# A change to a kernel

A Trainium2 kernel in raw Bass. Each change is traced through the code before it is run; then its result is given, and at the end why.

## The inputs

From the reference program:

~~~python
kernel_name = 'mk_hybrid_d1_jaxref_r8_3c020f'
~~~

The reference program's inputs, by name, type and shape:

~~~text
L0_attn_a_hidden_states: float32 [4, 512, 128]
L0_attn_a_rms1_w: float32 [128]
L0_attn_a_rms2_w: float32 [128]
L0_attn_a_in_proj_w: float32 [128, 512]
L0_attn_a_conv_w: float32 [256, 1, 4]
L0_attn_a_conv_b: float32 [256]
L0_attn_a_x_proj_w: float32 [256, 96]
L0_attn_a_dt_proj_w: float32 [64, 256]
L0_attn_a_dt_proj_b: float32 [256]
L0_attn_a_A_log: float32 [256, 16]
L0_attn_a_D_skip: float32 [256]
L0_attn_a_out_proj_w: float32 [256, 128]
L0_attn_a_router_w: float32 [128, 8]
L0_attn_a_Wg: float32 [8, 128, 512]
L0_attn_a_Wu: float32 [8, 128, 512]
L0_attn_a_Wd: float32 [8, 512, 128]
L0_attn_b_W_dq: float32 [64, 128]
L0_attn_b_W_uq: float32 [128, 64]
L0_attn_b_W_dkv: float32 [64, 128]
L0_attn_b_W_uk: float32 [128, 64]
L0_attn_b_W_uv: float32 [128, 64]
L0_attn_b_W_o: float32 [128, 128]
L0_ffn_w_gate: int32 [384, 128]
L0_ffn_w_up: int32 [384, 128]
L0_ffn_w_down: int32 [128, 384]
~~~

## The kernel

This version passes the check below. Parts that the changes do not touch are left out, as marked.

~~~python
from contextlib import ExitStack
import concourse.bass as bass
from concourse import mybir
F32 = mybir.dt.float32
BF16 = mybir.dt.bfloat16
F32R = mybir.dt.float32r
I32 = mybir.dt.int32
U32 = mybir.dt.uint32
ALU = mybir.AluOpType
ACT = mybir.ActivationFunctionType
AX = mybir.AxisListType.X
P = 128
# ... lines 13 to 21 left out
def build(nc, x_in, rms1_w, rms2_w, in_proj_w, conv_w, conv_b, x_proj_w, dt_proj_w, dt_proj_b,
          A_log, D_skip, out_proj_w, router_w, Wg, Wu, Wd, W_dq, W_uq, W_dkv, W_uk, W_uv, W_o,
          w_gate, w_up, w_down, out):
    NB, L, D = x_in.shape
    NT = NB * L // P
    TB = L // P
    DI = in_proj_w.shape[1] // 2
    CT = DI // P
    NS = A_log.shape[1]
    DC = conv_w.shape[2]
    RK = dt_proj_w.shape[0]
    NE, _, FF = Wg.shape
    FT = FF // P
    HID = w_gate.shape[0]
    HT = HID // P
    QL, KVL = W_dq.shape[0], W_dkv.shape[0]
    NH, HS = 16, D // 16
# ... lines 39 to 47 left out
    with ctx:
        def sb(name, shape, dt=F32):
            return ctx.enter_context(nc.sbuf_tensor(name, shape, dt))
        def sem(name):
            return ctx.enter_context(nc.semaphore(name))
        ps = ctx.enter_context(nc.psum_tensor("ps", [P, 8, 512], F32))
        def bank(k, n=1):
            return ps[:, k, :] if n == 1 else ps[:, k:k + n, :]
        x = sb("x", [P, NT, D])
        with nc.sbuf_tensor("r_rounded", [P, NB, L], F32R) as r_rounded:
# ... lines 58 to 62 left out
        with nc.sbuf_tensor("xT_rounded", [P, 2, L], F32R) as xT_rounded:
# ... lines 64 to 75 left out
        wdT = sb("wdT", [P, HT, D])
# ... lines 77 to 86 left out
        SPARE = 32
        HIDDEN_AT = 32 * 1024 - SPARE
        LATE_AT = HIDDEN_AT + 2 * HT * L
        ARENA = LATE_AT + LATE
# ... lines 91 to 97 stand in the diff
        at = [0]
        def carve(shape, dt=F32):
            n = 1
# ... lines 101 to 141 left out
        RING, STATES, SUMS, BS = 3, 3, 4, 3
# ... lines 143 to 183 left out
        slotu = scr[:, 128:128 + 2 * 2 * TH].bitcast(U32).rearrange("p (h k t) -> p h k t", h=2, k=2)
        ebt = scr[:, 256:256 + 2 * NBLK].bitcast(I32).rearrange("p (h b) -> p h b", h=2)
        ebk = scr[:, 320:320 + 2 * NBLK].rearrange("p (h b) -> p h b", h=2)
# ... lines 187 to 194 stand in the diff
        assert at[0] <= 2 * DI
        nm = carve([2, TB, 2, NH // 2])
        nr = carve([2, TB, 2, NH // 2])
        m3 = carve([2, 2, TB, 2, 3, NH // 4], BF16)
        qq = carve([SL, NH // 2, L], BF16)
        assert at[0] >= moe_from
        rows_at = at[0]
        qp = carve([2, 3, L], BF16)
# ... lines 203 to 208 left out
        kz = carve([SL, 2, NH // 2, L], BF16)
        vv = carve([NB, TB, NH, 32])
        fsg = carve([2, L])
        assert at[0] <= HIDDEN_AT
        at[0] = HIDDEN_AT
        fhh = carve([2, HT, L])
        assert at[0] == LATE_AT
        pt = carve([2, 4, L])
        ot = carve([4, L])
        mrow = carve([2, L], BF16)
# ... lines 219 to 224 stand in the diff
        yb = carve([YR, D])
        assert at[0] <= rows_at
        at[0] = rows_at
# ... lines 228 to 241 left out
        def kslot(b):
            return (SL - 1 - b) % SL
# ... lines 244 to 273 left out
        s_ones = [sem(f"ones_placed{b}") for b in range(SL)]
        s_vpad = sem("value_padding_ready")
        s_rows = sem("one_and_zero_rows_ready")
        s_kz = sem("key_rows_cleared")
# ... lines 278 to 315 left out
        s_u2 = sem("up_done")
# ... lines 317 to 323 left out
        s_cb = sem("expert_outputs_added")
        s_dst = sem("block_targets_ready")
        s_xr = sem("residual_added")
# ... lines 327 to 333 left out
        s_fh = sem("ffn_hidden_ready")
# ... lines 335 to 344 left out
        s_qk = [[sem(f"{w}_rows_placed{b}") for w in "qk"] for b in range(NB)]
# ... lines 346 to 355 left out
        s_pv = sem("pv_done")
# ... lines 357 to 361 left out
        def wait(eng, s, n):
            if not isinstance(n, int) or n > 0:
                eng.wait_ge(s, n)
        def tiles(b):
            return slice(TB * b, TB * b + TB)
        max_rows = bank(7).bitcast(BF16)[0:6 * (NH // 4), 0:L]
# ... lines 368 to 374 stand in the diff
            return slice(2 * TB * h, 2 * TB * h + 2 * TB)
        def state_of(b, n):
            return b * NS + n
# ... lines 378 to 382 left out
        for g in range(NST):
            if g - SUM_LAG in on_pool:
                sums.append(g - SUM_LAG)
            if g in on_dve:
                sums.append(g)
# ... lines 388 to 402 left out
        def turn(rows, cols=P):
            turn.n += 1
            k = [turn.n - 1 - g.start for g in PREPS if g.start < turn.n <= g.stop][0]
            return ps[0:rows, 7, k * P:k * P + cols]
        turn.n = 0
        PREPS = [slice(0, 4), slice(4, 8), slice(8, 11), slice(11, 14), slice(14, 15), slice(15, 17)]
        prep = []
        for src, dst in ((0, wgT), (1, wuT), (2, None)):
            for t in range(HT):
                cs = slice(t * P, t * P + P)
                prep.append((turn(P), wflt[:, src, cs], ident[:], True,
# ... lines 414 to 423 left out
        NPREP = len(prep)
        turns = (((0, 0, 0), (0, 2, P)), ((1, 0, 0), (1, 2, P)), ((0, 1, 0), (1, 1, 2 * P)), ((0, 3, 0),), ((1, 3, 0),))
        TURNS = len(turns)
# ... lines 427 to 434 stand in the diff
                (5, 0): [("tile", 3, 1), ("f_add", 2)], (5, 1): [("tile", 3, 2), ("f_down", 3), ("f_add", 3)]}
        steps, later, use = [], [], []
        for a in range(NB * PAIRS + HP + LAG):
            b, j = divmod(a, PAIRS)
            for n in range(1, NB):
                if a == max(0, PAIRS * n - 10):
                    later += [("norm", n), None, ("normalise", n), ("turn", n), ("qk", n, 0), ("qk", n, 1), ("vals", n)]
            turn_n = 0
            for i in range(2):
                c = 2 * (a - HP - LAG) + i
                unit = 0 <= c < NB * UNITS
                for part in PATTERN[i]:
                    if part == "maxima":
                        if b < NB:
                            steps.append(("maxima", b, j, turn_n))
                        turn_n += 1
                    elif part in (0, 1):
# ... lines 452 to 459 stand in the diff
                                if o < NB - 1:
                                    later += [("f_norm", 1, o), ("f_normalise", 1, o), ("f_turn", 1, o)]
                    elif part == "use":
                        steps += use
                        use = []
                    elif later:
                        short = later.pop(0)
                        if short:
                            steps.append(short)
                            if short[0] in uses:
                                use = [(uses[short[0]],) + short[1:]]
                steps += ramp.get((a, i), [])
# ... lines 472 to 478 stand in the diff
                  6: [("rank",)], 7: [("slots",)], 8: [("add_r", 0)], 9: [("add_r", 1)], 10: [("add_r", 2)],
                  11: [("add_r", 3), ("prep", 0)], 12: [("prep", 1)], 13: [("prep", 2)], 14: [("prep", 3)],
                  15: [("prep", 4)], 16: [("prep", 5)],
                  1: [("h2turn", 0), ("targets", 0)], 22: [("targets", 1)],
                  27: [("combine", 0), ("f_norm", 0, 0)], 28: [("f_normalise", 0, 0)], 29: [("f_turn", 0, 0), ("f_low", 0, 0)],
                  30: [("combine", 1), ("f_norm", 0, 1)], 31: [("f_normalise", 0, 1)], 33: [("f_turn", 0, 1), ("f_low", 0, 1)],
# ... lines 485 to 491 stand in the diff
            items.append(("block", i))
            if i in tile_after:
                items.append(("tile",) + tile_after[i])
        NITEM = len(items)
        left = [part for short in later if short
                for part in ([short, ("f_low",) + short[1:]] if short[0] == "f_turn" else [short])]
        before = [("o_turn", last, 0), ("o_turn", last, 1)] + left
# ... lines 499 to 501 left out
        last_ffn = before + [event for events in in_ffn.values() for event in events]
        LOAD_1, X_FROM = 15, 7
        def item(*what):
            return items.index(what)
        def tile_number(p, b, f):
            return (p * NB + b - 2) * HT + f
        assert PREPS[-1].stop == NPREP
        def attend(parts, events):
            for name, *args in events:
                if name in parts:
                    parts[name](*args)
        @block.sync
        def _(sp):
            for b in range(NB):
                sp.dma_start(x[:, tiles(b), :], xd[b]).then_inc(s_x[b], 16)
            sp.wait_ge(s_w, 16 * len(loads))
# ... lines 518 to 523 left out
            ):
                sp.dma_start(dst, src).then_inc(s_aw, 16)
            sp.dma_start(wde[:, :, :].rearrange("p e (t d) -> p e t d", t=FT),
                         Wd.rearrange("e (t p) d -> p e t d", p=P)).then_inc(s_wd, 16)
            sp.wait_ge(s_zr, 1)
            for h in range(2):
                sp.dma_start(moe_rows[h].rearrange("(p q) d -> p q d", p=P),
                             blank).then_inc(s_zf, 16)
            sp.wait_ge(s_cv, NB)
            sp.wait_ge(s_cd, NB)
            sp.wait_ge(s_dtp, CT * NB)
            sp.dma_start(wgu[:, :, 0, :], Wg.rearrange("e p f -> p e f")).then_inc(s_wg, 16)
            sp.dma_start(wgu[:, :, 1, :], Wu.rearrange("e p f -> p e f")).then_inc(s_wu, 16)
            def load_blocks(h):
                sp.wait_ge(s_op, NB)
                sp.wait_ge(s_sc[h], 16 * 2 * TH)
                for q in range(len(CH) - 1):
                    sp.dma_start(xg[h][:, CH[q]:CH[q + 1], :],
                                 moe_rows[h][CH[q] * P:CH[q + 1] * P, :].rearrange("(b p) d -> p b d", p=P)
                                 ).then_inc(s_xg[h][q], 16)
            def load_outputs(b):
                h, c = divmod(b, HB)
                for k in range(YR):
                    sp.wait_ge(s_yst[k], 16 * len([i for i in range(NBLK * (h + 1)) if i % YR == k]))
                sp.dma_start(got[b], moe_out[h][2 * c * L:2 * (c + 1) * L, :].rearrange(
                    "(j p k) d -> p j k d", p=P, k=2)).then_inc(s_ga[b], 16)
            load_blocks(0)
            load_blocks(1)
            def place_ones(b):
# ... lines 553 to 574 stand in the diff
                    sp.wait_ge(s_s2, 2 * UNITS * (b - SL + 1))
                if w == 0 and b:
                    if b < SL:
                        place_ones(b)
                    place_zeros(b)
                sp.wait_ge(s_qh, 2 * b + w + 1)
                place(b, w, (0,))
            def place_rest(b, w):
                sp.wait_ge(s_qp, 2 * (2 * b + w) + 2)
# ... lines 584 to 588 left out
            parts = dict(qk=place_first, qk_rest=place_rest)
            for i in range(2 * NBLK):
                attend(parts, in_moe.get(i, []))
            load_outputs(2)
            load_outputs(3)
            attend(parts, steps)
            for b in range(NB):
                sp.wait_ge(s_fa, NB + b + 1)
                sp.dma_start(od[b], x[:, tiles(b), :]).then_inc(s_out, 16)
            sp.wait_ge(s_out, 16 * NB)
        @block.gpsimd
        def _(pool):
# ... lines 601 to 658 left out
            for h in range(HB):
                pool.wait_ge(s_dl, HB * h + 1)
                G.tensor_tensor(dx[:, :, 0:L], delta[:, :, 0:L], xc[:, :, 0:L], ALU.mult).then_inc(s_dx, 1)
                for c in range(HB):
                    cs = slice(c * L, c * L + L)
                    pool.wait_ge(s_dx, HB * h + c + 1)
                    for n in range(NS):
# ... lines 666 to 669 left out
                        wait(pool, s_scan, CT * (g - RING + 1))
                        G.tensor_tensor(dBx[:, g % RING, :, :], dx[:, :, cs],
                                        bs[:, g % BS, :].unsqueeze(1).to_broadcast([P, CT, L]),
                                        ALU.mult).then_inc(s_dbx, 1)
                        if c == 0 and n == NS - 4:
                            pool.wait_ge(s_dl, HB * h + HB)
                            G.tensor_tensor(dx[:, :, L:HL], delta[:, :, L:HL], xc[:, :, L:HL], ALU.mult).then_inc(s_dx, 1)
                        p = g - POOL_LAG
                        if p in on_pool:
# ... lines 679 to 681 left out
                            k = sums.index(p)
                            wait(pool, s_ys, k - SUMS + 1)
                            G.tensor_tensor(hC[:, k % SUMS, :, :], hst[:, p % STATES, :, :],
                                            cp[:, :].unsqueeze(1).to_broadcast([P, CT, L]),
                                            ALU.mult).then_inc(s_hp, 1)
# ... lines 687 to 690 left out
            def clear_keys(b):
                G.memset(kz[:, kslot(b), :, :, :].rearrange("p r j l -> p (r j l)").bitcast(F32), 0.0).then_inc(s_kz, 1)
            def clear_values(b):
                v1 = vv[:, b].rearrange("p t h w -> p (t h) w")
                ch.link(G.memset(v1, 0.0))
                G.memset(v1[:, :, HS:HS + 1], 1.0).then_inc(s_vpad, 1)
            pool.wait_ge(s_op, NB)
            G.memset(onesr[:, :], 1.0)
            G.memset(zeror[:, :], 0.0).then_inc(s_rows, 1)
# ... lines 700 to 702 left out
                pool.wait_ge(s_yn, b * TB + qt + 1)
                G.tensor_tensor(x[:, TB * b + qt, :], x[:, TB * b + qt, :], yn[:, qt, :], ALU.add).then_inc(s_ya, 1)
            def split_qk(b, w):
# ... lines 706 to 712 stand in the diff
            def split_max(b, q):
                k, n = b % 2, 2 * b + q
                pool.wait_ge(s_mx, (2 * b + q + 1) * HP * TURNS)
                wait(pool, s_mt, n - 3)
                js = slice(HP * q, HP * q + HP)
                src, rest = nm[:, k, :, :, js], nr[:, k, :, :, js]
                first, second, third = (m3[:, k, q, :, :, c, :] for c in range(3))
                ch.link(G.tensor_copy(first, src))
                ch.link(G.tensor_tensor(rest, src, first, ALU.subtract))
                ch.link(G.tensor_copy(second, rest))
                G.tensor_tensor(third, rest, second, ALU.subtract).then_inc(s_m3, 1)
            parts = dict(norm=norm, f_norm=lambda p, b: norm(b), qk_rest=split_qk, split_max=split_max,
                         o_add=add_output)
            for i in range(2 * NBLK):
# ... lines 727 to 732 left out
                if i == 18:
                    pool.wait_ge(s_wpc, NPREP)
                    clear_keys(0)
                if 20 <= i < 20 + NB - 1:
                    clear_values(i - 20)
                attend(parts, in_moe.get(i, []))
# ... lines 739 to 750 stand in the diff
            ch = Chain(act, s_ach)
            for dst, src in loads:
                act.dma_start(dst, src).then_inc(s_w, 16)
            S.preload_act_table(ACT.Exp)
            act.wait_ge(s_w, 16 * len(loads))
            S.activation(aneg[:, :, :], aneg[:, :, :], ACT.Exp).then_inc(s_aexp, 1)
            def mamba_input(h, c, k):
                act.wait_ge(s_tr, HB * h + c + 1)
                S.activation(mamba_in(h, c), bank(k), ACT.Copy, scale=w1c[:, 0:1]).then_inc(s_xT, 1)
            for c in range(HB):
                mamba_input(0, c, c)
            def moe_input(b):
                act.wait_ge(s_tr2, b + 1)
                S.activation(h2T[:, b, :], bank((4, 5, 7, 7)[b]), ACT.Copy, scale=w2c[:, 0:1]).then_inc(s_h2T, 1)
            def logits(h):
                act.wait_ge(s_rt, h + 1)
                S.copy(wtok[:, tiles_of(h), :],
                       ps[:, 7 * h, 0:2 * TB * NE].rearrange("p (t e) -> p t e", e=NE)).then_inc(s_rx, 1)
            def router_exp(h):
                act.wait_ge(s_rs2, h + 1)
                S.activation(wtok[:, tiles_of(h), :], wtok[:, tiles_of(h), :], ACT.Exp).then_inc(s_re, 1)
            for h in range(HB):
                if h:
                    act.wait_ge(s_op, HB * h)
                for c in range(HB):
                    b = HB * h + c
                    banks = ((2, 3, 4, 5), (6, 7, 0, 1))[c]
                    for e in range(CT):
                        act.wait_ge(s_ip, 4 * b + e + 1)
                        S.copy(xip[:, c, e, 4:4 + L], bank(banks[e])).then_inc(s_xi, 1)
                    for e in range(CT):
                        act.wait_ge(s_ip, 4 * b + 2 + e + 1)
                        S.activation(zs[:, e, c * L:c * L + L], bank(banks[2 + e]), ACT.Silu).then_inc(s_zs, 1)
# ... lines 784 to 798 left out
                for c in range(HB):
                    b = HB * h + c
                    act.wait_ge(s_pj, b + 1)
                    S.copy(dts[0:RK, c, :], ps[0:RK, (4, 0)[c], :]).then_inc(s_dts, 1)
# ... lines 803 to 805 left out
                for c in range(HB):
# ... lines 807 to 809 left out
                    S.activation(u[:, c, :, :], u[:, c, :, :], ACT.Ln, bias=1.0).then_inc(s_u, 1)
                def copy_b(g):
                    act.wait_ge(s_bps, g + 1)
                    wait(act, s_dbx, g - BS + 1)
                    S.copy(bs[:, g % BS, :], bank(4 + g % 2)).then_inc(s_bs, 1)
                def copy_c(g):
                    act.wait_ge(s_cps, g + 1)
                    wait(act, s_hp, pool_count(g) - 1)
                    S.copy(cp[:, :], bank(2 + g % 2)).then_inc(s_cp, 1)
                def decay(g, n, c, e):
                    wait(act, s_scan, CT * (g - 1) + e + 1)
                    S.activation(bank(6 + e), delta[:, e, c * L:c * L + L], ACT.Exp,
# ... lines 822 to 835 left out
            def prep_copies(q):
                act.wait_ge(s_wp, PREPS[q].stop)
                for n, (src, _, _, _, dst, _) in list(enumerate(prep))[PREPS[q]]:
                    if n in (NPREP - 2, NPREP - 6):
                        S.activation(dst.rearrange("p (r d j) -> p j r d", r=2, d=HS),
                                     src.rearrange("p (j r d) -> p j r d", r=2, d=HS), ACT.Copy,
                                     scale=QS if n == NPREP - 2 else 1.0).then_inc(s_wpc, 1)
# ... lines 843 to 848 stand in the diff
                S.copy(xA[:, 0:L], bank(7)).then_inc(s_axT, 1)
# ... lines 850 to 856 stand in the diff
                act.wait_ge(s_vpad, b + 1)
                S.copy(vv[:, b, :, :, 0:HS], bank(7).rearrange("p (t h d) -> p t h d", t=TB, d=HS)).then_inc(s_vv, 1)
            def place_max(b, q):
                n = 2 * b + q
                act.wait_ge(s_mt, n + 1)
                if b:
                    act.wait_ge(s_mp[b - 1][q], 32)
# ... lines 864 to 877 stand in the diff
                    b, n = c // UNITS, c // TB
                    act.wait_ge(s_pv, c + 1)
                    wait(act, s_ott, b * TB)
                    S.copy(ot[:, n % 4, :], bank(6)).then_inc(s_ot, 1)
            def f_turn(p, b):
                act.wait_ge(s_ft, p * NB + b + 1)
                S.copy(ffn_input(p, b)[0], bank(7)).then_inc(s_fxT, 1)
            parts = dict(f_turn=f_turn, turn=turn, qk=first_part, vals=vals, place_max=place_max, scores=exps, values=outputs,
                         h2turn=lambda c: moe_input(HB + c), route=lambda: logits(1), top_a=lambda: router_exp(1), prep=prep_copies)
            def tile_silu(n):
                act.wait_ge(s_fg, n + 1)
                wait(act, s_fh, n - 1)
                S.activation(fsg[:, n % 2, :], bank(n % 2), ACT.Silu, scale=DQ).then_inc(s_fs, 1)
            def ramp_tile(b, f):
                tile_silu(tile_number(0, b, f))
                if (b, f) == (NB - 1, HT - 1):
                    S.preload_act_table(ACT.Exp)
            parts["tile"] = ramp_tile
            def block_input(i):
                act.wait_ge(s_xt, i + 1)
                if i > 1:
                    act.wait_ge(s_u2, item("block", i - 2) + 1)
                S.activation(xh[:, i % 2, :], ps[:, 5, 0:P], ACT.Copy,
                             scale=w2c[:, 0:1]).then_inc(s_xh, 1)
            def block_weights(i):
# ... lines 903 to 905 left out
                expert = S.value_load(ebt[0:1, h, k:k + 1], min_val=0, max_val=NE - 1)
# ... lines 907 to 910 left out
                if i > 1:
                    act.wait_ge(s_u2, item("block", i - 2) + 1)
                S.copy(wst[:, i % 2, :, :].rearrange("p g f -> p (g f)"),
# ... lines 914 to 918 left out
            for m, what in enumerate(items):
                act.wait_ge(s_g, m + 1)
                wait(act, s_hm, m - 1)
                S.activation(sg[:, m % 2, :], bank(m % 2), ACT.Silu,
                             scale=1.0 if what[0] == "block" else DQ).then_inc(s_sg, 1)
                if what[0] == "block":
                    i = what[1]
                    if i + 2 < 2 * NBLK:
# ... lines 927 to 932 stand in the diff
                for f in range(HT):
                    tile_silu(tile_number(1, b, f))
                    attend(parts, in_ffn.get((b, f), []))
        @block.vector
        def _(dve):
# ... lines 938 to 940 left out
            def moments(src, b, n=TB):
                t0 = TB * b
                for j in range(n):
                    last = V.bn_stats(stats[:, t0 + j, :], src[:, t0 + j, :])
# ... lines 945 to 952 left out
            def normalise(dst, src, t, rcol):
                return V.tensor_scalar(dst, src, mv[:, t, 0:1], rcol, ALU.subtract, ALU.mult)
# ... lines 955 to 999 left out
            def top_b(h):
                sl = tiles_of(h)
                dve.wait_ge(s_re, h + 1)
                wait(dve, s_rk, h)
# ... lines 1004 to 1043 left out
            for h in range(HB):
                for c in range(HB):
# ... lines 1046 to 1048 left out
                    V.tensor_scalar(acc, xip[:, c, 1, 1:1 + L], convw[:, 1, 0:1], None, ALU.mult).then_inc(s_cc, 1)
                    for k in range(1, DC):
                        dve.wait_ge(s_cc, (DC - 1) * b + k)
                        V.scalar_tensor_tensor(acc, xip[:, c, 1, 1 + k:1 + k + L], convw[:, 1, k:k + 1], acc,
                                               ALU.mult, ALU.add).then_inc(s_cd if k == DC - 1 else s_cc, 1)
                if h:
                    top_a(h - 1)
                for c in range(HB):
                    b = HB * h + c
                    cs = slice(c * L, c * L + L)
                    rows = slice(RK, RK + 2 * NS)
                    src = ps[rows, (4, 0)[c], :]
# ... lines 1061 to 1068 left out
                for c in range(HB):
# ... lines 1070 to 1074 left out
                    V.scalar_tensor_tensor(u[:, c, :, :], v[:, c, :, :], -1.0, v[:, c, :, :],
                                           ALU.mult, ALU.min).then_inc(s_v, 1)
# ... lines 1077 to 1085 left out
                def scan(g, e):
# ... lines 1087 to 1094 left out
                    V.tensor_tensor_scan(hst[:, g % STATES, e, :], bank(6 + e), dBx[:, g % RING, e, :], 0.0,
                                         ALU.mult, ALU.add).then_inc(s_scan, 1)
                def weigh(g):
# ... lines 1098 to 1102 left out
                    wait(dve, s_ys, k - SUMS + 1)
                    V.tensor_tensor(hC[:, k % SUMS, :, :], hst[:, g % STATES, :, :],
                                    bank(2 + g % 2).unsqueeze(1).to_broadcast([P, CT, L]), ALU.mult).then_inc(s_hc, 1)
                def gate(c):
                    dve.wait_ge(s_ys, state_of(HB * h + c, NS))
                    cs = slice(c * L, c * L + L)
                    V.tensor_tensor(zs[:, :, cs], bank(0, 2), zs[:, :, cs], ALU.mult).then_inc(s_yg, 1)
# ... lines 1110 to 1149 left out
            def add_r(b):
                V.tensor_tensor(x[:, tiles(b), :], x[:, tiles(b), :], r[:, tiles(b), :], ALU.add).then_inc(s_xr, 1)
            def combine(b):
                h, c = divmod(b, HB)
                dve.wait_ge(s_ga[b], 16)
                dve.wait_ge(s_xr, b + 1)
                for k in range(2):
# ... lines 1157 to 1160 left out
                    if k:
                        last.then_inc(s_cb, 1)
                        dve.wait_ge(s_cb, b + 1)
# ... lines 1164 to 1193 left out
            def f_low(p, b):
                dve.wait_ge(s_fxT, p * NB + b + 1)
                high, low = ffn_input(p, b)
                V.tensor_tensor(low, bank(7), high.bitcast(F32), ALU.subtract).then_inc(s_fxl, 1)
            def rest_part(b, w):
                dve.wait_ge(s_qh, 2 * b + w + 1)
                wait(dve, s_qp, 2 * (2 * b + w - 2) + 2)
                V.tensor_tensor(qr[:, w, :], bank(7), qp[:, w, 0, :], ALU.subtract).then_inc(s_qr, 1)
            def maxima(b, j, n):
# ... lines 1203 to 1206 left out
                wait(dve, s_mx, m - 1)
# ... lines 1208 to 1214 left out
            def finish(b, qt):
# ... lines 1216 to 1218 left out
                V.reciprocal(rs[:, qt, :], o[:, :, HS]).then_inc(s_rs, 1)
                dve.wait_ge(s_rs, n)
                wait(dve, s_ya, n - TB)
                V.tensor_tensor(yn[:, qt, :].rearrange("p (h d) -> p h d", d=HS), o[:, :, 0:HS],
                                rs[:, qt, :].unsqueeze(2).to_broadcast([P, NH, HS]), ALU.mult).then_inc(s_yn, 1)
            parts = dict(norm=norm, normalise=normalise_block, f_norm=f_norm, f_normalise=f_normalise, f_low=f_low, qk_rest=rest_part,
                         maxima=maxima, o_add=finish, h2norm=lambda: h2_norm(1, asked_h2), top_a=lambda: top_a(1),
                         top_b=lambda: top_b(1), slots=lambda: find_slots(1, rank_bank(1)), add_r=add_r, combine=combine,
                         targets=targets)
            def block_out(i):
                dve.wait_ge(s_dn, i + 1)
                wait(dve, s_yst[i % YR], 16 * (i // YR))
                V.tensor_copy(yb[:, i % YR, :], ps[:, 6, 0:D]).then_inc(s_yb, 1)
            def hid(p, b, f):
                n = tile_number(p, b, f)
                dve.wait_ge(s_fs, n + 1)
# ... lines 1235 to 1241 stand in the diff
                q = p * NB + b
                dve.wait_ge(s_fd, q + 1)
                V.scalar_tensor_tensor(x[:, tiles(b), :], bank(down_bank(p, b)).rearrange("p (j d) -> p j d", j=TB),
                                       DQ * DQ, x[:, tiles(b), :], ALU.mult, ALU.add).then_inc(s_fa, 1)
            parts.update(f_add=lambda b: add(0, b), tile=lambda b, f: hid(0, b, f))
            for m, what in enumerate(items):
                dve.wait_ge(s_sg, m + 1)
                dve.wait_ge(s_u2, m + 1)
                if what[0] == "block":
                    i = what[1]
                    wait(dve, s_dn, i - 1)
                    V.tensor_tensor(hs[:, i % 2, :], sg[:, m % 2, :], bank(2 + m % 2), ALU.mult).then_inc(s_hm, 1)
                    if i:
                        block_out(i - 1)
                    attend(parts, in_moe.get(i, []))
                else:
                    b, f = what[1:]
                    wait(dve, s_fd, b)
                    V.tensor_tensor(fh0[:, f, :], sg[:, m % 2, :], bank(2 + m % 2), ALU.mult).then_inc(s_hm, 1)
            block_out(2 * NBLK - 1)
            attend(parts, steps)
            attend(parts, before)
            for b in range(NB):
                for f in range(HT):
# ... lines 1266 to 1271 left out
        def _(pe):
# ... lines 1273 to 1283 left out
            def prepare(q):
                pe.wait_ge(s_wflt, 1)
                pe.wait_ge(s_aw, 16 * 9)
                wait(pe, s_wpc, PREPS[q].start)
# ... lines 1288 to 1312 left out
            for h in range(HB):
# ... lines 1314 to 1359 left out
                def spread_b(g):
                    n, c = g % NS, g // NS % HB
                    wait(pe, s_bs, g - 1)
                    mm(bank(4 + g % 2), row(n), bc3[0:96, c * L:c * L + L]).then_inc(s_bps, 1)
                def spread_c(g):
# ... lines 1365 to 1367 left out
                    else:
                        wait(pe, s_hc, dve_count(g - 2))
# ... lines 1370 to 1373 left out
                def ysum(g):
# ... lines 1375 to 1378 left out
                    src = hC[:, sums.index(g) % SUMS, :, :]
# ... lines 1380 to 1395 left out
                wait(pe, s_sl, h)
# ... lines 1397 to 1415 left out
            def turn_last(c):
                pe.wait_ge(s_r, NB)
                wait(pe, s_h2T, HB + c)
# ... lines 1419 to 1422 left out
            def block_turn(i):
# ... lines 1424 to 1427 left out
                wait(pe, s_xh, i)
                T.transpose(ps[:, 5, 0:P], xg[h][:, k, 0:D], ident[:]).then_inc(s_xt, 1)
            def gate_up(i):
# ... lines 1431 to 1433 left out
                wait(pe, s_sg, m - 1)
# ... lines 1435 to 1438 left out
                wait(pe, s_hm, m - 1)
# ... lines 1440 to 1442 left out
                last.then_inc(s_u2, 1)
            def down(i, e):
                pe.wait_ge(s_hm, item("block", i) + 1)
                wait(pe, s_yb, i)
                for f in range(FT):
                    last = mm(ps[:, 6, 0:D], hs[:, i % 2, f * P:f * P + P],
# ... lines 1449 to 1456 left out
            def turn(b):
                pe.wait_ge(s_an, b + 1)
                bank7((s_axT,), (b + 1,))
                for j in range(TB):
                    last = T.transpose(ps[:, 7, j * P:j * P + P], nb[:, b % 2, j, :], ident[:])
# ... lines 1462 to 1466 left out
            def vals(b):
                bank7((s_vv,), (b + 1,))
                for j in range(TB):
                    last = mm(ps[:, 7, j * P:j * P + P], xA[:, j * P:j * P + P], vx[:])
                last.then_inc(s_av, 1)
# ... lines 1472 to 1478 stand in the diff
                m = (b * PAIRS + j) * TURNS + n
                wait(pe, s_mx, m - 1)
                for r, qt, col in turns[n]:
                    w = (qt + 1) * P
                    last = mm(ps[:, 4 + m % 2, col:col + w], qq[:, b % SL, j, qt * P:qt * P + P],
                              kz[:, kslot(b), r, j, 0:w])
# ... lines 1485 to 1493 left out
            def scores(c, q):
                b, u, kt = c // UNITS, c // TB % 4, c % TB
                if c == q == 0:
                    pe.wait_ge(s_fh, tile_number(0, NB - 1, HT - 1) + 1)
                if c % (UNITS // 2) == 0 and q == 0:
                    pe.wait_ge(s_mp[b][u // 2], 32)
                wait(pe, s_ex, 2 * (c - 1) + q + 1)
                for r in range(2):
                    mm(ps[:, 2 * q + r, kt * P:L], kz[:, kslot(b), r, 2 * u + q, kt * P:kt * P + P],
                       qq[:, b % SL, 2 * u + q, kt * P:L], stop=False)
                for r in range(2):
                    last = mm(ps[:, 2 * q + r, kt * P:kt * P + P], identb[:], kmask[:], start=False)
                last.then_inc(s_s2, 1)
            def values(c):
                b, u, kt = c // UNITS, c // TB % 4, c % TB
                pe.wait_ge(s_ex, 2 * c + 2)
                if c == 0:
                    pe.wait_ge(s_fa, NB)
                if kt == 0:
# ... lines 1513 to 1519 stand in the diff
                if o_bank(b, qt) == 7:
                    bank7((s_yn,), (b * TB + qt + 1,))
                elif qt > 1:
                    pe.wait_ge(s_yn, b * TB + qt - 1)
                for u in range(4):
                    last = T.transpose(ps[:, o_bank(b, qt), u * P:u * P + P], ot[:, u, qt * P:qt * P + P], ident[:])
                last.then_inc(s_ott, 1)
            def f_turn(p, b):
                pe.wait_ge(s_fn, p * NB + b + 1)
                bank7((s_fxl,), (p * NB + b + 1,))
                for j in range(TB):
                    last = T.transpose(ps[:, 7, j * P:j * P + P], nb[:, b % 2, j, :], ident[:])
                last.then_inc(s_ft, 1)
            parts = dict(f_turn=f_turn, turn=turn, qk=qk, vals=vals, maxima=maxima, place_max=place_max, scores=scores,
                         values=values, o_turn=finish, h2turn=turn_last, route=lambda: router(1), rank=rank_last, prep=prepare)
# ... lines 1535 to 1538 left out
            def two_parts(o, w, f, p, b):
                high, low = ffn_input(p, b)
                mm(o, w[:, f * P:f * P + P], high, stop=False)
                return mm(o, w[:, f * P:f * P + P], low, start=False)
            def moe_tile(b, f):
                m = item("tile", b, f)
                pe.wait_ge(s_fxl, b + 1)
                wait(pe, s_sg, m - 1)
                two_parts(bank(m % 2), wgT, f, 0, b).then_inc(s_g, 1)
                wait(pe, s_hm, m - 1)
                two_parts(bank(2 + m % 2), wuT, f, 0, b).then_inc(s_u2, 1)
            def ffn_tile(p, b, f):
                n = tile_number(p, b, f)
                pe.wait_ge(s_fxl, p * NB + b + 1)
                wait(pe, s_fh, n - 1)
                two_parts(bank(n % 2), wgT, f, p, b).then_inc(s_fg, 1)
                two_parts(bank(2 + n % 2), wuT, f, p, b).then_inc(s_fu, 1)
            def ffn_down(p, b):
                q = p * NB + b
                if p == 0 and b < 2:
                    pe.wait_ge(s_hm, item("tile", b, HT - 1) + 1)
                    bank7((s_fa,), (b + 1,))
                    src, o = fh0, 7
                else:
                    pe.wait_ge(s_fh, tile_number(p, b, HT - 1) + 1)
# ... lines 1564 to 1570 stand in the diff
                                  wdT[:, f, :], start=(f == 0), stop=(f == HT - 1))
                last.then_inc(s_fd, 1)
            parts.update(f_down=lambda b: ffn_down(0, b), tile=lambda b, f: ffn_tile(0, b, f))
            expert = []
            for what in items:
# ... lines 1576 to 1582 left out
                expert.append(T.value_load(ebt[0:1, h, k:k + 1], min_val=0, max_val=NE - 1))
# ... lines 1584 to 1588 left out
                attend(parts, in_moe.get(i, []))
            down(2 * NBLK - 1, expert[-1])
            pe.wait_ge(s_hm, NITEM)
            attend(parts, steps)
            attend(parts, before)
# ... lines 1594 to 1606 left out
def kernel(**inputs):
# ... lines 1608 to 1613 left out
    for name in _INS:
        a = _np.ascontiguousarray(inputs[name])
        arrays[f"in_{name}"] = a
        args.append(nc.dram_tensor(f"in_{name}", a.shape, _mybir.dt.from_np(a.dtype), kind="ExternalInput").ap())
# ... lines 1618 to 1621 left out
~~~

## The check

Each version is built for the chip and then run in the instruction-level simulator with its race detector on. The run must end, and the outputs must be finite and agree with the reference within bounds. A version can fail by a data race, a semaphore race, a deadlock, NaN or inf, wrong values, a read of memory that it has not written, or a refusal by the build. The simulator fills memory that was never written with NaN and refuses most reads of bytes that still belong to an earlier tile.

## Change 1, to the kernel above

~~~diff
--- before.py
+++ after.py
@@ -91,7 +91,9 @@
         H2T_AT, XE_AT = 4112, LATE_AT + 13 * L
         with (nc.sbuf_tensor("below_h2T", [P, H2T_AT], F32),
               nc.sbuf_tensor("h2T_rounded", [P, NB, L], F32R) as h2T_rounded,
-              nc.sbuf_tensor("below_xE", [P, XE_AT - H2T_AT - NB * L], F32),
+              nc.sbuf_tensor("below_hidden", [P, HIDDEN_AT - H2T_AT - NB * L], F32),
+              nc.sbuf_tensor("hidden_rounded", [P, NB, L], F32R) as hidden_rounded,
+              nc.sbuf_tensor("below_xE", [P, XE_AT - HIDDEN_AT - NB * L], F32),
               nc.sbuf_tensor("xE_rounded", [P, L], F32R) as xE_rounded):
             pass
         arena = sb("arena", [P, ARENA])
@@ -187,8 +189,7 @@
         target = scr[:, 384:384 + 2 * NBLK].bitcast(U32).rearrange("p (h b) -> p h b", h=2)
         second = scr[:, 448:448 + NBLK]
         at[0] = 0
-        QR = 7 * HS
-        MR = QR + 3
+        QR = 7
         SL = 3
         onesr = carve([L], BF16)
         zeror = carve([L], BF16)
@@ -219,6 +220,7 @@
         assert at[0] == XE_AT
         xE = carve([L])
         junk = carve([2, L])
+        pts = (pt[:, 0], pt[:, 1], r[:, :, :].rearrange("p (g k) d -> p g (k d)", g=4))
         fh0 = vv[:, NB - 1].rearrange("p t h w -> p (t h w)")[:, 0:HT * L].rearrange("p (f l) -> p f l", f=HT)
         at[0] = moe_from
         xh = carve([2, P])
@@ -368,7 +370,9 @@
         def ffn_input(p, b):
             high = ((xT_rounded[:, 0, :], xT_rounded[:, 1, :], xE_rounded[:, :], xT_rounded[:, 0, :])[b] if p
                     else h2T_rounded[:, b, :])
-            return high, r_rounded[:, b, :]
+            return high, (hidden_rounded if p else r_rounded)[:, b, :]
+        def hidden(p, b):
+            return pt[:, b % 2, 0:HT, :] if p else fhh[:, b % 2, :, :]
         def o_bank(b, qt):
             return 6 if b == NB - 1 and qt % 2 else 7
         def tiles_of(h):
@@ -427,8 +431,8 @@
         PAIRS, UNITS, LAG = NH // 2, (NH // 4) * TB, 2
         HP = PAIRS // 2
         uses = {"qk": "qk_rest", "o_turn": "o_add", "f_turn": "f_low"}
-        PATTERN = (("maxima", 0, "use", "maxima", 1, "maxima", "values", "short"),
-                   (0, "use", "maxima", 1, "maxima", "values", "short"))
+        PATTERN = (("maxima", 0, "use", "maxima", 1, "values", "maxima", "short"),
+                   (0, "use", "maxima", 1, "maxima", "short"))
         ramp = {(1, 1): [("combine", 2), ("f_norm", 0, 2)], (2, 0): [("f_normalise", 0, 2), ("f_turn", 0, 2)],
                 (2, 1): [("f_low", 0, 2), ("combine", 3), ("f_norm", 0, 3)], (3, 0): [("tile", 2, 0), ("f_normalise", 0, 3)],
                 (3, 1): [("tile", 2, 1), ("f_turn", 0, 3)], (4, 0): [("f_low", 0, 3), ("tile", 2, 2)], (4, 1): [("tile", 3, 0), ("f_down", 2)],
@@ -452,8 +456,8 @@
                         if unit:
                             steps.append(("scores", c, part))
                     elif part == "values":
-                        if 0 < c <= NB * UNITS:
-                            steps.append(("values", c - 1))
+                        if 2 <= c <= NB * UNITS:
+                            steps += [("values", c - 2), ("values", c - 1)]
                             if c % UNITS == 0:
                                 o = c // UNITS - 1
                                 later = [("o_turn", o, qt) for qt in range(TB)] + later
@@ -472,7 +476,8 @@
             if b < NB and j % HP == HP - 1:
                 steps.append(("split_max", b, j // HP))
                 later = [None, ("place_max", b, j // HP)] + later
-        steps.append(("values", NB * UNITS - 1))
+        for c in range(NB * UNITS - 2, NB * UNITS):
+            steps.append(("values", c))
         steps += use
         last = NB - 1
         in_moe = {0: [("h2norm",)], 2: [("h2turn", 1)], 3: [("route",)], 4: [("top_a",)], 5: [("top_b",)],
@@ -485,7 +490,6 @@
                   34: [("f_down", 0)], 35: [("f_add", 0), ("norm", 0)], 36: [("normalise", 0)], 37: [("turn", 0)],
                   38: [("qk", 0, 0)], 39: [("qk_rest", 0, 0)], 40: [("qk", 0, 1)], 41: [("qk_rest", 0, 1)], 42: [("vals", 0)],
                   43: [("f_down", 1)], 44: [("f_add", 1)]}
-        ramp_first = steps[:steps.index(("qk_rest", 1, 0))]
         tile_after = {30: (0, 0), 31: (0, 1), 32: (0, 2), 34: (1, 0), 35: (1, 1), 36: (1, 2)}
         items = []
         for i in range(2 * NBLK):
@@ -553,22 +557,23 @@
                 sp.wait_ge(s_rows, 1)
                 sp.wait_ge(s_kz, b + 1)
                 for r in range(2):
-                    sp.dma_start(kz[64 * r + QR:64 * r + MR, kslot(b), r, :, :],
+                    sp.dma_start(kz[64 * r + QR:64 * r + QR + 24:8, kslot(b), r, :, :],
                                  onesr[0:3, :].unsqueeze(1).to_broadcast([3, PAIRS, L])).then_inc(s_ones[b], 16)
             def place_zeros(b):
                 if b == 2:
                     sp.wait_ge(s_fu, tile_number(0, NB - 1, HT - 1) + 1)
                 for r in range(2):
-                    sp.dma_start(qq[64 * r + QR:64 * r + 64, b % SL, :, :],
-                                 zeror[0:64 - QR, :].unsqueeze(1).to_broadcast([64 - QR, PAIRS, L])
+                    sp.dma_start(qq[64 * r + QR:64 * r + 64:8, b % SL, :, :],
+                                 zeror[0:8, :].unsqueeze(1).to_broadcast([8, PAIRS, L])
                                  ).then_inc(s_qz[b], 16)
             def place(b, w, parts):
                 g = kslot(b) if w else b % SL
                 for n, part in enumerate(((0, 0, 1, 0, 2, 1, 1), (0, 1, 0, 2, 0, 1, 2))[w]):
-                    if part in parts:
+                    if part in parts and w == 0:
+                        sp.dma_start(qq[n:P:8, g, :, :], qp[:, w, part, :]).then_inc(s_qk[b][w], 16)
+                    elif part in parts:
                         for r in range(2):
-                            rows = slice(64 * r + HS * n, 64 * r + HS * n + HS)
-                            sp.dma_start(kz[rows, g, r, :, :] if w else qq[rows, g, :, :],
+                            sp.dma_start(kz[64 * r + n:64 * r + 64:8, g, r, :, :],
                                          qp[64 * r:64 * r + 64, w, part, :]).then_inc(s_qk[b][w], 16)
             def place_first(b, w):
                 if b >= SL:
@@ -706,7 +711,7 @@
                 n = 2 * b + w
                 pool.wait_ge(s_qr, n + 1)
                 if b:
-                    pool.wait_ge(s_qk[b - 1][w], 16 * 14)
+                    pool.wait_ge(s_qk[b - 1][w], 16 * (7, 14)[w])
                 G.tensor_copy(qp[:, w, 1, :], qr[:, w, :]).then_inc(s_qp, 1)
                 pool.wait_ge(s_qp, 2 * n + 1)
                 G.tensor_tensor(qp[:, w, 2, :], qr[:, w, :], qp[:, w, 1, :], ALU.subtract).then_inc(s_qp, 1)
@@ -739,12 +744,7 @@
             put_block(2 * NBLK - 1)
             pool.wait_ge(s_fd, 2)
             clear_values(NB - 1)
-            pool.wait_ge(s_u2, NITEM)
-            clear_keys(1)
-            attend(parts, ramp_first)
-            pool.wait_ge(s_cb, NB)
-            clear_keys(2)
-            attend(parts, steps[len(ramp_first):] + last_ffn)
+            attend(parts, steps + last_ffn)
         @block.scalar
         def _(act):
             S = nc.scalar
@@ -843,6 +843,14 @@
                     else:
                         S.copy(dst, src).then_inc(s_wpc, 1)
             S.preload_act_table(ACT.Silu)
+            def clear_keys(b):
+                S.copy(kz[:, kslot(b), :, :, :].rearrange("p r j l -> p (r j l)").bitcast(F32).rearrange(
+                    "p (n l) -> p n l", l=L // 2),
+                       zeror[:, :].bitcast(F32).unsqueeze(1).to_broadcast([P, 2 * PAIRS, L // 2])).then_inc(s_kz, 1)
+            def clear_last(b):
+                if b == NB - 1:
+                    act.wait_ge(s_cb, NB)
+                    clear_keys(2)
             def turn(b):
                 act.wait_ge(s_at, b + 1)
                 wait(act, s_av, b)
@@ -850,7 +858,7 @@
             def first_part(b, w):
                 act.wait_ge(s_aq, 2 * b + w + 1)
                 if b:
-                    act.wait_ge(s_qk[b - 1][w], 16 * 14)
+                    act.wait_ge(s_qk[b - 1][w], 16 * (7, 14)[w])
                 S.copy(qp[:, w, 0, :], bank(7)).then_inc(s_qh, 1)
             def vals(b):
                 act.wait_ge(s_av, b + 1)
@@ -864,14 +872,16 @@
                 S.copy(mrow[0:6 * HP, q, :], max_rows).then_inc(s_mr, 1)
                 act.wait_ge(s_mr, n + 1)
                 for r in range(2):
-                    act.dma_start(qq[64 * r + QR:64 * r + MR, b % SL, HP * q:HP * q + HP, :],
+                    act.dma_start(qq[64 * r + QR:64 * r + QR + 24:8, b % SL, HP * q:HP * q + HP, :],
                                   mrow[3 * HP * r:3 * HP * (r + 1), q, :]).then_inc(s_mp[b][q], 16)
             def exps(c, q):
                 kt = c % TB
                 if q == 0:
-                    wait(act, s_pv, c - 1)
+                    wait(act, s_pv, c - 2)
+                    if c == 2:
+                        act.wait_ge(s_xr, NB)
                 act.wait_ge(s_s2, 2 * c + q + 1)
-                S.activation(pt[:, c % 2, 2 * q:2 * q + 2, kt * P:L], ps[:, 2 * q:2 * q + 2, kt * P:L],
+                S.activation(pts[c % 3][:, 2 * q:2 * q + 2, kt * P:L], ps[:, 2 * q:2 * q + 2, kt * P:L],
                              ACT.Exp).then_inc(s_ex, 1)
             def outputs(c):
                 if c % TB == TB - 1:
@@ -927,6 +937,10 @@
                         block_input(i + 2)
                         block_weights(i + 2)
                     attend(parts, in_moe.get(i, []))
+            parts["combine"] = clear_last
+            act.wait_ge(s_u2, NITEM)
+            act.wait_ge(s_kz, 1)
+            clear_keys(1)
             attend(parts, steps)
             attend(parts, before)
             for b in range(NB):
@@ -1235,7 +1249,9 @@
                 dve.wait_ge(s_fu, n + 1)
                 if f == 0:
                     wait(dve, s_fd, p * NB + b - 1)
-                V.tensor_tensor(fhh[:, b % 2, f, :], fsg[:, n % 2, :], bank(2 + n % 2), ALU.mult).then_inc(s_fh, 1)
+                    if p:
+                        dve.wait_ge(s_pv, NB * UNITS)
+                V.tensor_tensor(hidden(p, b)[:, f, :], fsg[:, n % 2, :], bank(2 + n % 2), ALU.mult).then_inc(s_fh, 1)
             def down_bank(p, b):
                 return 4 + b % 2 if p else (7, 7, 6, 6)[b]
             def add(p, b):
@@ -1472,7 +1488,7 @@
             def maxima(b, j, n):
                 if j == n == 0:
                     for w in range(2):
-                        pe.wait_ge(s_qk[b][w], 16 * 14)
+                        pe.wait_ge(s_qk[b][w], 16 * (7, 14)[w])
                     pe.wait_ge(s_qz[b], 32)
                     if b < SL:
                         pe.wait_ge(s_ones[b], 32)
@@ -1513,7 +1529,7 @@
                     wait(pe, s_ot, c // TB)
                 for g in range(4):
                     last = mm(ps[32 * g:32 * g + 32, 6, kt * P:L], vv[:, b, kt, 4 * u + g, :],
-                              pt[:, c % 2, g, kt * P:L], start=(kt == 0), stop=(kt == TB - 1))
+                              pts[c % 3][:, g, kt * P:L], start=(kt == 0), stop=(kt == TB - 1))
                 last.then_inc(s_pv, 1)
             def finish(b, qt):
                 pe.wait_ge(s_ot, 4 * (b + 1))
@@ -1564,7 +1580,7 @@
                     wait(pe, s_fa, q - 1 if p else b)
                     if p == 0:
                         pe.wait_ge(s_yb, 2 * NBLK)
-                    src, o = fhh[:, b % 2], 4 + b % 2 if p else 6
+                    src, o = hidden(p, b), 4 + b % 2 if p else 6
                 for t in range(TB):
                     for f in range(HT):
                         last = mm(ps[:, o, t * P:t * P + P], src[:, f, t * P:t * P + P],
~~~

### Trace

1. Hunks in order.
 - Allocation: `hidden_rounded` [P,NB,L] F32R placed at HIDDEN_AT; `below_xE` shortened.
 - `QR` 56→7, `MR` dropped.
 - `pts`: two `pt` slots plus a view of `r`.
 - `ffn_input`: the low half for p=1 moves from `r_rounded` to `hidden_rounded`. `hidden(p,b)`: `fhh` for p=0, `pt` for p=1.
 - `PATTERN`, the "values" branch and the tail: values issued in pairs.
 - `ramp_first` removed.
 - `place_ones`, `place_zeros`, `place`, `place_max`: partitions with step 8; `s_qk` totals (7,14).
 - Pool loses `clear_keys(1)`, `clear_keys(2)`, the `s_u2` wait and the `s_cb` wait. ACT gains a `clear_keys` as `S.copy` from `zeror`, plus `clear_last`.
 - `exps` and `values`: three slots, `s_pv` wait c-2, `s_xr` wait.
 - `hid`: `s_pv` wait. `ffn_down`: `hidden`.

2. Sizes. The patterns give HT=3, TB=4, L=512; PAIRS=8, HS=8, D=128, NB=4, UNITS=16. HIDDEN_AT=32736, `fhh` is 6L, LATE_AT=HIDDEN_AT+6L and XE_AT=LATE_AT+13L. The fillers sum to H2T_AT+4L+(HIDDEN_AT-H2T_AT-4L)+4L+(15L)=XE_AT, so `xE_rounded` keeps its address. `hidden_rounded` covers the first 4L of `fhh`, with no new space.

3. Does f_low(1,0) overwrite `fhh` while `ffn_down(0,2)` or `(0,3)` reads it? Those downs are in ramp steps (4,1) and (5,1). f_turn(1,0) enters `later` only at c=16, a=14. DVE waits `s_fxT` ≥ 5, which ACT raises after `s_ft` ≥ 5, raised by PE after the downs. The Trainium skill says matmuls complete in program order. Closed by `dve.wait_ge(s_fxT, p * NB + b + 1)`.

4. Row layout. Was qp row p=64r+8d+j, destination row 64r+8n+d? The old `[8,8,L]` destination from 64 rows says so. The new `qq[n:P:8]` holds 16 partitions, index 8r+d, times 8 pairs: 128 rows in the same order, landing at 64r+8d+n. `kz[64*r+n:64*r+64:8]` holds 8 partitions, d=0..7, same rows. Query and key agree for n=0..6. The n=7 rows are 64r+7+8d. `place_zeros`: 7..63 step 8 is 8 rows, source `zeror[0:8]`. `place_ones` and `place_max`: QR to QR+24 step 8 is 7,15,23, three rows; for r=1, 71,79,87. The remaining n=7 key rows are zero from the clear. The partition step stands in dim 0 of a DMA; the Trainium skill requires a one-row step of compute operands, and for DMA requires that partitions come from dim 0, which holds.

5. Counts of `s_qk`. For w=0 there are 7 DMAs, 112; for w=1, 14 DMAs, 224. The waits in `split_qk`, `first_part` and `maxima` all use `16 * (7, 14)[w]`. The total is split over `place_first` and `place_rest`; the body of `place_rest` is partly left out, but it goes through `place` with the other parts. The counts match.

6. Schedule. Maxima per a: 3+2=5=TURNS. For i=0, c is even. At c=2: scores(2,0), scores(2,1), then values(0), values(1). The last a is 37: c=62 gives values 60,61; the tail adds 62,63. All 64 occur once.

7. Deadlock or slot reuse? `exps(c)` writes slot c%3, last read by values(c-3); `wait(act, s_pv, c - 2)` covers exactly 0..c-3. For c=4, values(1) was issued at step c=2. For c=5, values(2) is issued at step c=4 before scores(5). For c=63 the wait is 61, values(60), issued at c=62. PE values(c) waits `s_ex` 2c+2, raised by exps already queued. Bank 6: values(4) waits `s_ot` 1, from outputs(3) at step 4. At c=20 outputs(19) needs `s_ott` 4: the o_turns of batch 0 pop at c=16,17,18,19, before the place_max inserted at the end of a=15. No cycle.

8. `r` as third slot. [P,16,128] becomes [P,4,512], the shape of a `pt` slot. Are low halves of pass 0 still being read there? scores(0,0) waits `s_fh` for tile (0,3,2); its PE reads, and those of tiles 0 and 1, precede scores on PE, and `exps(2)` waits `s_s2`. The DVE writer f_low(0,3) precedes through `s_fxl`. `add_r` readers are closed by `act.wait_ge(s_xr, NB)`. Pass 1 no longer uses `r`.

9. Pass-1 hidden in `pt`. DVE writes after `s_pv` ≥ 64, so every values read is over, and every exps write before it. Slot b%2 reuse: `wait(dve, s_fd, p * NB + b - 1)` covers down b-2. `ffn_down` reads `hidden(p, b)`, the same place. Closed.

10. ACT `clear_keys`. Output: 8192 bf16 = 4096 F32, as 16×256; input `zeror` 512 bf16 = 256 F32, broadcast to 16×256. Shapes agree, operands in SBUF. Is `zeror` written first? Pool writes it before `clear_keys(0)`, which raises `s_kz`; ACT waits `s_kz` 1. Each Pool core finishes its share in order, and completion needs all eight, so the earlier memset is done.

11. Can two producers confuse `s_kz`? ACT increments only after seeing 1, so 1 is Pool's, 2 and 3 are ACT's, in order. Sync waits b+1. Slot kslot(1)=1 is cleared after `s_u2` NITEM, kslot(2)=0 after `s_cb` NB, the same conditions Pool used. `clear_last` is registered after the MoE loop, and acts only at combine(3), ramp (2,1). DVE's combine(3) needs `s_ga[3]`, loaded by sync before its steps. ACT stopping there does not feed back.

12. Waits lost on Pool: `s_u2`, `s_cb` no longer precede Pool's steps. split_max waits `s_mx`, raised by DVE's `maxima`, which follow those on PE after the blocks; split_qk waits `s_qr` and `s_qk`; add_output waits `s_yn`. Norm's own waits are left out, yet f_norm(0,0) and (0,1) already ran on Pool before those removed waits. Among Pool's accesses after i=18, `put_block` from `yb`, which lies below `rows_at`, and `clear_values` in `vv` are in separate carves from slot 1.

13. Weighing: no printed line yields a fault. The riskiest new accesses are ACT's clear of slot 1, now across engines, closed by `act.wait_ge(s_u2, NITEM)` with `act.wait_ge(s_kz, 1)`, and the exps into `r`, closed by `s_s2` behind PE's `s_fh` wait. The remaining doubt is the left-out arena overlays. The forecast is a pass.

Verdict before the run: it passes the check (chance of passing: 77 in 100).

### Result

The version passed the check. It also gave the right result on a Trainium2 chip.

## Why change 1 passed

A near version produced NaN or inf:

~~~text
NonfiniteError: arena has 1 nan elements, 0.006103515625%
~~~

From that version to this one:

~~~diff
--- before.py
+++ after.py
@@ -564,6 +564,6 @@
                     sp.wait_ge(s_fu, tile_number(0, NB - 1, HT - 1) + 1)
                 for r in range(2):
-                    sp.dma_start(qq[64 * r + QR + 24:64 * r + 64:8, b % SL, :, :],
-                                 zeror[0:5, :].unsqueeze(1).to_broadcast([5, PAIRS, L])
+                    sp.dma_start(qq[64 * r + QR:64 * r + 64:8, b % SL, :, :],
+                                 zeror[0:8, :].unsqueeze(1).to_broadcast([8, PAIRS, L])
                                  ).then_inc(s_qz[b], 16)
             def place(b, w, parts):
~~~

The place most easily broken is the interleaved row layout. In each 64-row half, rows 7, 15 and 23 of `qq` hold the three parts of the row maximum, but `place_max` writes them only after the maxima are found. `maxima` already multiplies all 128 partitions: `qq[:, b % SL, j, qt * P:qt * P + P]` against `kz`, whose rows 7, 15 and 23 are ones from `place_ones`. Those query rows must therefore be zero first. The line `qq[64 * r + QR:64 * r + 64:8, b % SL, :, :]`, with eight `zeror` rows, supplies that, and `pe.wait_ge(s_qz[b], 32)` orders it before the matmul.

The near version started at `QR + 24`, so it zeroed only rows 31, 39, 47, 55 and 63 and left 7, 15 and 23 to their old contents. Its semaphore count was still 32. The message's 1 element at 0.006103515625% is 1 in 16384, the size of a 128 by 128 operand, which fits the `qq` block. A single NaN, not whole rows, suggests that old arena bytes were read as BF16. The operand is likely, as the message names only `arena`. For batch 3, slot 0 would still hold batch 0's maxima: not run.

The deciding rule comes from the code: a full-height matmul reads every row, so each must be written by then.

The trace in hindsight. Step 4 decided most: it matched query and key rows and counted the eight rows of `place_zeros`. Step 4 left one gap: it never asked what rows 7, 15 and 23 hold when `maxima` reads them, nor cited `s_qz`; the near run answers that. Step 5 rested in part on the left-out body of `place_rest`, and step 12 on the left-out `norm` and `put_block` lines. The pass settles those, and the doubt in step 13 over left-out arena overlays, for this run; the stated chip run also gave the right result.

To carry over. When rows of a matmul operand are moved and some are filled only after a first use, check that every row in its partition range is written, and waited for, before that first matmul.
